# A change to a kernel

A Trainium2 kernel in raw Bass. Each change is traced through the code before it is run; then its result is given, and at the end why.

## The inputs

The reference program's inputs, by name, type and shape:

~~~text
x: float32 [6250, 256]
src: int32 [200000]
dst: int32 [200000]
edge_weight: float32 [200000]
node_vec: float32 [6250]
L0_gnn_gat_w: float32 [256, 256]
L0_gnn_gat_a_src: float32 [4, 64]
L0_gnn_gat_a_tgt: float32 [4, 64]
L0_gnn_gat_b: float32 [256]
L0_gnn_ln_local_g: float32 [256]
L0_gnn_ln_local_b: float32 [256]
L0_gnn_ln_global_g: float32 [256]
L0_gnn_ln_global_b: float32 [256]
L0_gnn_ln2_g: float32 [256]
L0_gnn_ln2_b: float32 [256]
L0_gnn_in_proj_w: float32 [512, 256]
L0_gnn_conv_w: float32 [256, 4]
L0_gnn_conv_b: float32 [256]
L0_gnn_x_proj_w: float32 [48, 256]
L0_gnn_dt_proj_w: float32 [256, 16]
L0_gnn_dt_proj_b: float32 [256]
L0_gnn_A_log: float32 [256, 16]
L0_gnn_D_param: float32 [256]
L0_gnn_out_proj_w: float32 [256, 256]
L0_gnn_wl: float32 [256, 256]
L0_gnn_wg: float32 [256, 256]
L0_gnn_ff1_w: float32 [512, 256]
L0_gnn_ff1_b: float32 [512]
L0_gnn_ff2_w: float32 [256, 512]
L0_gnn_ff2_b: float32 [256]
L0_ffn_Wg: float32 [256, 8]
L0_ffn_bg: float32 [8]
L0_ffn_W1: float32 [8, 256, 512]
L0_ffn_b1: float32 [8, 512]
L0_ffn_W2: float32 [8, 512, 256]
L0_ffn_b2: float32 [8, 256]
~~~

## The kernel

This version passes the check below. Parts that the changes do not touch are left out, as marked.

~~~python
from contextlib import ExitStack
import numpy as np
import concourse.bass as bass
from concourse import mybir
ALU = mybir.AluOpType
ACT = mybir.ActivationFunctionType
F32 = mybir.dt.float32
BF16 = mybir.dt.bfloat16
I32 = mybir.dt.int32
AX_X = mybir.AxisListType.X
RMAX = bass.bass_isa.ReduceOp.max
P = 128
N, D, E = 6250, 256, 200000
NT = -(-N // P)
NP = NT * P
LAST = N - (NT - 1) * P
TG = 7
KD = D // P
NH, FO = 4, 64
ROW = D + NH
SC = 512
NJ = SC // P
ES = -(-E // SC)
NQ = ES + NT - 1
QT = 4
EC = QT * P - (NT - 1)
GU = 4
SRC_HI, SRC_LO = NP // FO, FO
DC = 1564
DB = 34
NS, DR, CONV = 16, 16, 4
TC, RB = 224, 112
TS = TC // RB
# ... lines 34 to 37 left out
NE, HID = 8, 512
HT = HID // P
TOP = 2
RX = D + 1
PR = 2 * P
# ... lines 43 to 50 stand in the diff
def apart(eng, passed):
    eng.sem_inc(passed, 1)
def from_one(nc, *sems):
    for x in sems:
        nc.gpsimd.sem_inc(x, 1)
    nc.all_engine_barrier()
def from_sixteen(sp, w, dram, *sems):
    for n, x in enumerate(sems):
        sp.dma_start(dram["spare"][n], w["iota"][0:16, 0:16]).then_inc(x, 16)
    for x in sems:
        sp.wait_ge(x, 16)
class Slot:
    def __init__(self, i, n):
        self.i, self.n, self.number = i, n, i * BODY + n
    def __add__(self, slots):
        return Slot(self.i, self.n + slots)
    def __sub__(self, slots):
        return Slot(self.i, self.n - slots)
    def of(self, length):
        return self.i * (BODY // length) + self.n // length
class Steps:
    def __init__(self, eng, sem, i=0, per=0, first=1):
        self.eng, self.sem, self.i, self.per, self.n, self.first = eng, sem, i, per, 0, first
    def __call__(self, ins, wait=True):
        self.n += 1
        ins.then_inc(self.sem, 1)
# ... lines 77 to 79 left out
    def wait(self):
        self.eng.wait_ge(self.sem, self.first + self.i * self.per + self.n)
    def end(self):
        assert self.n == self.per, (self.sem, self.n, self.per)
def build(nc, a, out):
    ctx = ExitStack()
    with ctx:
        def keep(name, shape, dt=F32):
            return ctx.enter_context(nc.sbuf_tensor(name, shape, dt))
        held = []
        def sem(name):
            held.append(nc.alloc_semaphore(name=name))
            return held[-1]
        def stage(run, *more):
            run(nc, sem, w, *more)
# ... lines 95 to 98 left out
        w = {
            "iota": keep("iota", [P, 512]), "part": keep("part", [P, 1]), "ident": keep("ident", [P, P]),
            "before": keep("before", [P, P]), "ones": keep("ones", [P, P]),
            "score": keep("score", [P, NT, 2 * NH]),
            "rank": keep("rank", [P, NT], I32), "eps": keep("eps", [P, 1]),
        }
# ... lines 105 to 110 stand in the diff
            "routed_x": nc.dram_tensor("routed_x", [(NE * CAP + 1) * PR, RX], F32).ap(),
            "spare": nc.dram_tensor("spare", [TG, 16, 16], F32).ap(),
            "out": out,
        }
        stage(constants)
        with nc.sbuf_tensor("XN", [P, NT, D], F32) as XN:
            w.update(XN=XN)
            stage(project, a, dram)
# ... lines 119 to 125 stand in the diff
                    nc.sbuf_tensor("taken", [P, NE], F32) as taken, nc.sbuf_tensor("plan", [1, 2, EP], I32) as plan_of:
                w.update(W2=W2, taken=taken, plan=plan_of)
                stage(nodes, a, dram)
                stage(plan, dram)
                stage(experts, a, dram)
def constants(nc, sem, w):
    drawn, step = sem("iota_drawn"), sem("const_step")
    from_one(nc, drawn, step)
    with nc.sbuf_tensor("iota_i", [P, 512], I32) as iota_i, nc.sbuf_tensor("part_i", [P, 1], I32) as part_i, \
            nc.Block() as block:
        @block.gpsimd
        def _(pool):
            nc.gpsimd.iota(iota_i[:], pattern=[[1, 512]], base=0, channel_multiplier=0).then_inc(drawn, 1)
            nc.gpsimd.iota(part_i[:], pattern=[[1, 1]], base=0, channel_multiplier=1).then_inc(drawn, 1)
# ... lines 140 to 143 left out
            done(nc.vector.tensor_copy(w["iota"][:], iota_i[:]))
            done(nc.vector.tensor_copy(w["part"][:], part_i[:]))
            done(nc.vector.memset(w["ones"][:], 1.0))
            done(nc.vector.memset(w["eps"][:], EPS))
            done(nc.vector.tensor_scalar(w["ident"][:], w["iota"][:, 0:P], w["part"][:, 0:1], None, ALU.is_equal))
            done(nc.vector.tensor_scalar(w["before"][:], w["iota"][:, 0:P], w["part"][:, 0:1], None, ALU.is_lt))
def project(nc, sem, w, a, dram):
    loaded = [sem(f"x_loaded{j}") for j in range(TG)]
    w_loaded, scaled, stats, root = sem("gat_w_loaded"), sem("x_scaled"), sem("x_stats"), sem("x_root")
    turned, turned_sb, rows, rows_sb = sem("xn_turned"), sem("xn_turned_sb"), sem("proj_rows"), sem("proj_rows_sb")
    stored = [sem(f"table_stored{j}") for j in range(TG)]
    passed = sem("passed")
    wv, wv_sb, eps_set, kept = sem("score_weights"), sem("score_weights_sb"), sem("eps_set1"), sem("score_kept")
    with ExitStack() as ctx:
        sb = lambda n, s, t=F32: ctx.enter_context(nc.sbuf_tensor(n, s, t))
        ps = lambda n, s: ctx.enter_context(nc.psum_tensor(n, s, F32))
# ... lines 160 to 164 left out
        pT = [ps(f"px_pt{b}", [P, KD, P]) for b in range(2)]
# ... lines 166 to 172 left out
        def _(sp):
# ... lines 174 to 176 left out
            with sp.Fori(0, NT // TG) as i:
                for j in range(TG):
                    sp.wait_ge(scaled, 1 + i * TG)
# ... lines 180 to 211 left out
                nc.vector.tensor_copy(w["score"][:, bass.ds(i * TG, TG), :], TR[:, :, D:]).then_inc(kept, 1)
# ... lines 213 to 224 left out
        def _(pe):
# ... lines 226 to 232 left out
            with pe.Fori(0, NT // TG) as i:
                def turn(j):
                    pe.wait_ge(scaled, 1 + i * TG + j + 1)
                    pe.wait_ge(turned_sb, 1 + i * TG + max(j - 1, 0))
                    for k in range(KD):
                        mm = nc.tensor.transpose(pT[j % 2][:, k, :], XS[:, j, k * P:(k + 1) * P], w["ident"][:])
                    mm.then_inc(turned, 1)
# ... lines 240 to 261 left out
def degrees(nc, sem, w, a, dram):
    loaded, split, hot, hot_used, keyed, stored = (sem(f"deg_{n}") for n in (
        "loaded", "split", "hot", "hot_used", "keyed", "stored"))
    with ExitStack() as ctx:
        sb = lambda n, s, t=F32: ctx.enter_context(nc.sbuf_tensor(n, s, t))
        src, hi_i, lo_i = sb("dg_src", [P, DC], I32), sb("dg_hi", [P, DC], I32), sb("dg_lo", [P, DC], I32)
        hi, lo, iota = sb("dg_hif", [P, DC], BF16), sb("dg_lof", [P, DC], BF16), sb("dg_iota", [P, P], BF16)
# ... lines 269 to 288 left out
            done(nc.vector.tensor_copy(iota[:], w["iota"][:, 0:P]))
# ... lines 290 to 314 left out
def ranks(nc, sem, w, a, dram):
    loaded, turned, part, placed, stored, kept, blank, below, summed, one = (sem(f"rank_{n}") for n in (
        "loaded", "turned", "part", "placed", "stored", "kept", "blank", "below", "summed", "one"))
    with ExitStack() as ctx:
        sb = lambda n, s, t=F32: ctx.enter_context(nc.sbuf_tensor(n, s, t))
        KB, KC, less = sb("rk_kb", [P, NP]), sb("rk_kc", [P, NT]), sb("rk_less", [P, 2, NP], BF16)
        KR, pK = sb("rk_kr", [NT, P]), ctx.enter_context(nc.psum_tensor("rk_pk", [P, NT], F32))
        same, R, RF = sb("rk_same", [P, 2, P]), sb("rk_r", [P, NT, 3]), sb("rk_rf", [P, NT])
        ONE, after, ALL = sb("rk_one", [P, 1], BF16), sb("rk_after", [P, P]), sb("rk_all", [P, NT])
        pC = ctx.enter_context(nc.psum_tensor("rk_pc", [P, NT], F32))
        Z, ZR = sb("rk_blank", [RB, 2 * TS, D]), sb("rk_blank_row", [P, 2, RX])
# ... lines 326 to 338 left out
        def _(pe):
            pe.wait_ge(loaded, 32)
            nc.tensor.transpose(pK[:], KR[:], w["ident"][0:NT, 0:NT]).then_inc(turned, 1)
            pe.wait_ge(one, 2)
            nc.tensor.matmul(pC[:], less[:, 0, 0:P], less[:, 0, 0:NT], start=True, stop=False, skip_group_check=True)
            for t in range(1, NT):
# ... lines 345 to 348 left out
                mm.then_inc(summed, 1)
        @block.vector
        def _(dve):
            done = Steps(dve, part)
            nc.vector.memset(Z[:], 0.0).then_inc(blank, 1)
            nc.vector.memset(ZR[:, :, 0:D], 0.0).then_inc(blank, 1)
            for r in range(2):
                nc.vector.tensor_scalar(ZR[:, r, D:], w["part"][:], float(NP + r * P), None, ALU.add).then_inc(blank, 1)
            nc.vector.memset(R[:, 0, 0:1], 0.0)
            dve.wait_ge(loaded, 32)
            dve.wait_ge(turned, 1 + 1)
# ... lines 360 to 362 left out
            done(nc.vector.tensor_scalar(after[:], w["before"][:], -1.0, 1.0, ALU.mult, ALU.add))
            for t in range(NT):
                k = KC[:, t:t + 1]
                if t:
                    if t >= 2:
                        dve.wait_ge(summed, max(t - 2, 1))
# ... lines 369 to 372 left out
                done(nc.vector.scalar_tensor_tensor(same[:, 0], KB[:, t * P:(t + 1) * P], k, w["before"][:], ALU.is_le,
                                                    ALU.mult, accum_out=R[:, t, 1:2]), wait=False)
# ... lines 375 to 377 left out
            dve.wait_ge(below, NT - 1)
            done(nc.vector.tensor_reduce(RF[:], R[:], AX_X, ALU.add))
            done(nc.vector.tensor_scalar(ALL[:], w["iota"][:, 0:NT], -float(P), float(P * (NT - 1)), ALU.mult, ALU.add))
            done(nc.vector.tensor_tensor(RF[:], RF[:], ALL[:], ALU.add))
            dve.wait_ge(summed, NT - 1)
# ... lines 383 to 385 left out
        def _(pool):
            pool.wait_ge(placed, 1 + 1)
            for t in range(NT):
                pool.indirect_dma_start(
                    out=dram["sorted_x"], in_=w["XN"][:, t, :], in_offset=None,
                    out_offset=bass.IndirectOffsetOnAxis(ap=w["rank"][:, t:t + 1], axis=0)).then_inc(stored, 16)
            pool.wait_ge(stored, 16 * NT)
# ... lines 393 to 406 stand in the diff
        B = NT - 1
        VI, VF, TH = sb("pt_vi", [B, ES], I32), sb("pt_vf", [B, ES]), sb("pt_th", [B, 2])
        LE, BK, AT = sb("pt_le", [B, ES]), sb("pt_bk", [B, 1]), sb("pt_at", [B, 1])
        GE = sb("pt_ge", [B, QT * P])
# ... lines 411 to 416 stand in the diff
        from_one(nc, step, below, turned, picked, most, copied)
        block = ctx.enter_context(nc.Block())
        score, TSC = w["score"], w["tile_score"]
# ... lines 420 to 425 stand in the diff
            done(nc.vector.tensor_reduce(top[:], score[:, :, 0:NH].rearrange("p t h -> p h t"), AX_X, ALU.max))
            dve.wait_ge(loaded, 16)
            done(nc.vector.tensor_copy(VF[:], VI[:]))
            done(nc.vector.tensor_scalar(TH[:, 0:1], w["part"][0:B, 0:1], float(P), float(P), ALU.mult, ALU.add))
            done(nc.vector.tensor_scalar(LE[:], VF[:], TH[:, 0:1], 0.0, ALU.is_lt, ALU.add, accum_out=BK[:]))
            done(nc.vector.tensor_tensor(AT[:], BK[:], w["part"][0:B, 0:1], ALU.add))
            nc.vector.tensor_scalar(GE[:], w["iota"][0:B, :], AT[:, 0:1], None, ALU.is_gt).then_inc(below, 1)
            dve.wait_ge(turned, 1 + 1)
            done(nc.vector.tensor_copy(tile_of[:], pRow[:]))
            done(nc.vector.tensor_scalar(KC[:], pCol[:], -float(P), None, ALU.mult), wait=False)
            for t in range(QT):
                done(nc.vector.tensor_scalar(QC[:, t:t + 1], w["part"][:], float(t * P), None, ALU.add), wait=False)
            done.wait()
            done(nc.vector.tensor_tensor(CC[:], QC[:], pCol[:], ALU.subtract))
# ... lines 440 to 464 stand in the diff
            nc.tensor.matmul(pRow[:], w["ones"][0:B, 0:1], GE[:], start=True, stop=True)
            for t in range(QT):
                mm = nc.tensor.matmul(pCol[:, t:t + 1], GE[:, t * P:(t + 1) * P], w["ones"][0:B, 0:1], start=True,
# ... lines 468 to 478 stand in the diff
            pool.wait_ge(step, 1 + 1)
            nc.gpsimd.partition_all_reduce(top_all[:], top[:], P, RMAX).then_inc(most, 1)
            pool.wait_ge(picked, 1 + 1)
            for t in range(QT):
                for s_, name in ((0, "src"), (1, "dst")):
# ... lines 484 to 503 stand in the diff
        WO, CW, CB = sb("mb_wo", [P, KD, D]), sb("mb_cw", [P, KD, CONV]), sb("mb_cb", [P, KD])
        DTB, DP, A = sb("mb_dtb", [P, KD]), sb("mb_dp", [P, KD]), sb("mb_a", [P, KD, NS])
        AE, SEL = sb("mb_ae", [P, KD, NS]), sb("mb_sel", [3 * 2 * NS, 2 * NS, P], BF16)
        X, XT, XR = sb("mb_x", [RB, TS, D]), sb("mb_xt", [P, KD, TC]), sb("mb_xr", [P, KD, CONV - 1 + TC])
        XC, SZ, DT, U = (sb(f"mb_{n}", [P, 2, KD, TC]) for n in ("xc", "sz", "dt", "u"))
        CV, V, EX, LN, T1 = (sb(f"mb_{n}", [P, KD, TC]) for n in ("cv", "v", "ex", "ln", "t1"))
        MASK = sb("mb_mask", [P, KD, TC], I32)
        PARTS, MID = sb("mb_parts", [3 * 2 * NS, 2, TC], BF16), sb("mb_mid", [2 * NS, TC], BF16)
        REST = sb("mb_rest", [2 * NS, TC])
        DTR = sb("mb_dtr", [BX, TC])
# ... lines 514 to 520 stand in the diff
        ACC = w["ACC"]
        xs = dram["sorted_x"].rearrange("(c r p) d -> c p r d", p=RB, r=TS)
        ys = dram["sorted_y"].rearrange("(c r p) d -> c p r d", p=RB, r=TS)
        block = ctx.enter_context(nc.Block())
        early = lambda v, least: isinstance(v, int) and v < least
# ... lines 526 to 532 left out
        def _(pool):
            half = BODY // 2
            def fill(i, h):
                nc.gpsimd.tensor_copy(IX[:, h], srcT[:, bass.ds(i * BODY + h * half, half), :]).then_inc(s["index"], 1)
            def slot(S):
                b, q, h = S.n % (2 * GU), S.number, S.n // half
                if not early(q, 2 * GU):
                    pool.wait_ge(s["summed"], q - 2 * GU + 1)
# ... lines 541 to 545 left out
                if S.n % half == 0:
                    pool.wait_ge(s["index"], S.i * 2 + h + 1)
# ... lines 548 to 559 left out
        def _(sp):
            fold = lambda n: a[n].rearrange("(k p) n -> p k n", p=P)
            for dst, name in ((WI, "in_proj_wT"), (WP, "x_proj_wT"), (WO, "out_proj_wT"), (CW, "conv_w"), (A, "A_log")):
                sp.dma_start(dst[:], fold(name)).then_inc(s["weights"], 16)
            sp.dma_start(WD[2 * NS:, :], a["dt_proj_wT"]).then_inc(s["weights"], 16)
            for dst, name in ((CB, "conv_b"), (DTB, "dt_proj_b"), (DP, "D_param")):
                sp.dma_start(dst[:], a[name]).then_inc(s["weights"], 16)
            def load(c):
                if not early(c, 1):
                    sp.wait_ge(s["xT"], c)
                at = xs[bass.ds(c, 1)].rearrange("o p r d -> p (o r) d")
                sp.dma_start(X[:], at).then_inc(s["x"], 16)
# ... lines 572 to 585 stand in the diff
        @block.vector
        def _(dve):
            nc.vector.memset(ACC[:], 0.0).then_inc(s["cleared"], 1)
            nc.vector.memset(EM[:], -3e38).then_inc(s["cleared"], 1)
            for b in range(3):
                q = slice(b * 2 * NS, (b + 1) * 2 * NS)
                nc.vector.tensor_tensor(
# ... lines 593 to 628 stand in the diff
            def scale(p):
                q, n = p.number, p.n
                g, at = n // GU % 2, slice(n % GU * NJ, (n % GU + 1) * NJ)
                dve.wait_ge(s["weight"], p.of(GU) + 1)
                rows = G[g][:, at, 0:D].rearrange("p j (h f) -> p j h f", h=NH)
                nc.vector.tensor_tensor(rows, rows, G[g][:, at, D:].unsqueeze(3).to_broadcast([P, NJ, NH, FO]),
                                        ALU.mult).then_inc(s["scaled"], 1)
            def add(p):
                q = p.number
                k = dve.value_load(tile_of[0:1, bass.ds(q, 1)], min_val=0, max_val=NT - 1)
                at = ACC[:, bass.ds(k, 1), :].rearrange("p o d -> p (o d)")
# ... lines 640 to 646 stand in the diff
                if not early(m, 2):
                    dve.wait_ge(s["h"], (m - 1) * KD)
                nc.vector.tensor_tensor(dB[:, n % 2], U[:, n // NS % 2], pBC[n % 2][:, 0, :].unsqueeze(1).to_broadcast([P, KD, TC]),
                                        ALU.mult).then_inc(s["dB"], 1)
            def scan(p, k):
                m, n = p.number, p.n
                if k == 0:
                    dve.wait_ge(s["dB"], m + 1)
                    dve.wait_ge(s["dA"], m + 1)
                    if not early(m, 2):
                        dve.wait_ge(s["h0"], m - 1)
                nc.vector.tensor_tensor_scan(H[:, n % 2, k, :], dA[:, n % 2, k, :], dB[:, n % 2, k, :],
                                             H0[:, k, n % NS:n % NS + 1], ALU.mult, ALU.add).then_inc(s["h"], 1)
            def read_out(p):
                m, n = p.number, p.n
                dve.wait_ge(s["h"], (m + 1) * KD)
                if not early(m, 2):
# ... lines 664 to 670 stand in the diff
                elif at in (6, 7):
                    dve.wait_ge(s["in_sb"], c + 1)
                    for t in ((0, 1) if at == 6 else (2, 3)):
                        for k in range(KD):
# ... lines 675 to 682 left out
                elif at == 10:
# ... lines 684 to 687 left out
                    nc.vector.tensor_copy(MID[:], REST[:]).then_inc(s["bx_mid"], 1)
                elif at == 11:
                    dve.wait_ge(s["bx_mid"], c + 1)
                    nc.vector.tensor_tensor(PARTS[4 * NS:, b, :], REST[:], MID[:], ALU.subtract).then_inc(s["bx_lo"], 1)
# ... lines 692 to 724 left out
                dve.wait_ge(s["skip"], (c + 1) * KD)
                nc.vector.tensor_tensor(Y[:], Y[:], SZ[:, b], ALU.mult).then_inc(s["gated"], 1)
            def slot(S, last=False):
                n, c = S.n, S.of(NS)
# ... lines 729 to 760 stand in the diff
            run(dve, slot)
            slot(Slot(0, SLOTS), last=True)
            add(Slot(0, SLOTS - 2))
            add(Slot(0, SLOTS - 1))
            give_out(NC - 1, (NC - 1) % 2)
            dve.wait_ge(s["added"], SLOTS)
            nc.vector.tensor_reduce(top[:], EM[:].rearrange("p c h -> p h c"), AX_X, ALU.max).then_inc(s["top"], 1)
            dve.wait_ge(s["all"], 1)
        @block.scalar
# ... lines 770 to 781 stand in the diff
                    act.wait_ge(s["h"], (m - 1) * KD)
                for k in range(KD):
                    ins = nc.scalar.activation(dA[:, n % 2, k, :], DT[:, n // NS % 2, k, :], ACT.Exp,
                                               scale=A[:, k, n % NS:n % NS + 1])
                ins.then_inc(s["dA"], 1)
            def prepare(c, b, at):
                if at == 3:
                    act.wait_ge(s["xT"], c + 1)
                    nc.scalar.copy(XT[:], wide(pM[0])).then_inc(s["xT_sb"], 1)
                elif at == 5:
                    act.wait_ge(s["history"], c + 1)
                    act.wait_ge(s["in"], c + 1)
                    nc.scalar.copy(XR[:, :, CONV - 1:], wide(pM[1])).then_inc(s["in_sb"], 1)
# ... lines 795 to 802 left out
                elif at == 10:
                    act.wait_ge(s["bx"], c + 1)
                    nc.scalar.copy(PARTS[0:2 * NS, b, :], pM[1][0:2 * NS, 0:TC]).then_inc(s["bx_hi"], 1)
                    act.wait_ge(s["bx_rest"], c + 1)
                    nc.scalar.copy(DTR[2 * NS:, :], pM[1][2 * NS:BX, 0:TC]).then_inc(s["dt_row"], 1)
                    act.wait_ge(s["bx_mid"], c + 1)
                    nc.scalar.copy(PARTS[2 * NS:4 * NS, b, :], MID[:]).then_inc(s["bx_mid_sb"], 1)
                elif at == 11:
# ... lines 811 to 815 left out
                    nc.scalar.activation(LN[:], V[:], ACT.Abs).then_inc(s["abs"], 1)
                    act.wait_ge(s["abs"], c + 1)
                    nc.scalar.activation(EX[:], LN[:], ACT.Exp, scale=-1.0).then_inc(s["e"], 1)
                elif at == 12:
                    act.wait_ge(s["e"], c + 1)
                    nc.scalar.activation(LN[:], EX[:], ACT.Ln, bias=1.0).then_inc(s["ln"], 1)
                elif at == 14:
                    act.wait_ge(s["dt"], c + 1)
            def give_out(c, at):
                if at == 3:
                    act.wait_ge(s["o"], c + 1)
                    nc.scalar.copy(O[:], wide(pM[1])).then_inc(s["o_sb"], 1)
                elif at == 5:
                    act.wait_ge(s["oT"], c + 1)
                    if not early(c, 1):
                        act.wait_ge(s["stored"], c * 16)
                    nc.scalar.copy(OR[:], pM[0][0:RB, :].rearrange("p (r d) -> p r d", r=TS)).then_inc(s["oT_sb"], 1)
# ... lines 833 to 839 stand in the diff
                if not early(c, 1):
# ... lines 841 to 848 stand in the diff
            run(act, slot)
            give_out(NC - 1, 3)
            give_out(NC - 1, 5)
# ... lines 852 to 884 stand in the diff
                m, n = p.number, p.n
                if n % NS == 0:
                    pe.wait_ge(s["bx_mid_sb"], p.of(NS) + 1)
                    pe.wait_ge(s["bx_lo"], p.of(NS) + 1)
# ... lines 889 to 894 left out
            def sum_up(p):
                m, n = p.number, p.n
                pe.wait_ge(s["hc"], m + 1)
                if n % NS == 0 and not early(m, NS):
                    pe.wait_ge(s["skip"], p.of(NS) * KD)
                nc.tensor.matmul(pY[:], w["ident"][:], HC[:, n % 2], start=n % NS == 0,
                                 stop=n % NS == NS - 1).then_inc(s["y"], 1)
# ... lines 902 to 940 left out
            def give_out(c, at):
# ... lines 942 to 946 left out
                elif at == 4:
                    pe.wait_ge(s["o_sb"], c + 1)
                    pe.wait_ge(s["xT_sb"], c + 3)
                    for r in range(TS):
                        for k in range(KD):
                            mm = nc.tensor.transpose(pM[0][0:RB, r * D + k * P:r * D + (k + 1) * P],
                                                     O[:, k, r * RB:(r + 1) * RB], w["ident"][:])
                    mm.then_inc(s["oT"], 1)
# ... lines 955 to 962 stand in the diff
                if not early(S.number, 2):
                    gather_sums(S - 2)
# ... lines 965 to 974 stand in the diff
            run(pe, slot)
            sum_up(Slot(0, SLOTS - 1))
            gather_sums(Slot(0, SLOTS - 2))
            gather_sums(Slot(0, SLOTS - 1))
# ... lines 979 to 986 left out
def nodes(nc, sem, w, a, dram):
    s = {n: sem(f"nd_{n}") for n in (
# ... lines 989 to 993 left out
    with ExitStack() as ctx:
        sb = lambda n, s_, t=F32: ctx.enter_context(nc.sbuf_tensor(n, s_, t))
        ps = lambda n, s_: ctx.enter_context(nc.psum_tensor(n, s_, F32))
# ... lines 997 to 1004 left out
        Y = [sb(f"nd_y{b}", [P, TG, D]) for b in range(2)]
# ... lines 1006 to 1008 left out
        X = sb("nd_x", [P, TG, D])
# ... lines 1010 to 1014 left out
        RS, NB = [sb(f"nd_rs{n}", [P, TG]) for n in range(4)], [sb(f"nd_nb{n}", [P, TG]) for n in range(4)]
# ... lines 1016 to 1020 left out
        pT = [ps(f"nd_pt{b}", [P, 4 * P]) for b in range(2)]
        pG = [ps(f"nd_pg{b}", [P, 512]) for b in range(3)]
        pB = [ps(f"nd_pb{b}", [P, 2, D]) for b in range(2)]
        pS = ps("nd_ps", [P, 512])
# ... lines 1025 to 1027 left out
        rows = lambda t, i: t.rearrange("(g j p) d -> g p j d", p=P, j=TG)[i]
# ... lines 1029 to 1128 left out
                nc.vector.tensor_tensor(U[:], U[:], E[:], ALU.add).then_inc(s["added"], 1)
# ... lines 1130 to 1229 left out
            did(nc.vector.tensor_scalar(PRI[:], w["iota"][:, 0:NE], -1.0, float(NE), ALU.mult, ALU.add), wait=False)
            did(nc.vector.tensor_scalar(IDS[:], w["iota"][:, 0:TG], float(P), w["part"][:, 0:1], ALU.mult, ALU.add), wait=False)
# ... lines 1232 to 1234 left out
            did(nc.vector.tensor_scalar(BM[:], w["before"][:], -1.0, None, ALU.add), wait=False)
# ... lines 1236 to 1275 left out
        def _(act):
            def turn_in(i, part):
                for c, (k, src, t) in enumerate(chunks):
# ... lines 1279 to 1286 left out
                    nc.scalar.activation((HLT, HAT)[src][:, k, t * 512:t * 512 + n], pT[u % 2][:, 0:n], ACT.Identity,
                                         bias=b[:, k:k + 1], scale=g[:, k:k + 1]).then_inc(s["turned_sb"], 1)
# ... lines 1289 to 1303 left out
            def second_norm(i, u):
# ... lines 1305 to 1307 left out
                for j in pairs[u]:
                    ins = nc.scalar.activation(U2[i % 2][:, j, 0:D], X[:, j, :], ACT.Identity, bias=NB[3][:, j:j + 1],
                                               scale=RS[3][:, j:j + 1])
# ... lines 1311 to 1320 left out
            def global_norm(i):
                wait(act, "global_stats", i + 1)
                for j in range(TG):
                    ins = nc.scalar.activation(Y[i % 2][:, j, :], Y[i % 2][:, j, :], ACT.Identity, bias=NB[1][:, j:j + 1],
                                               scale=RS[1][:, j:j + 1])
# ... lines 1326 to 1330 left out
            def out_norm(i):
                root(2, slice(0, TG), "out_var", i + 1, "out_root")
                wait(act, "out_stats", i + 1)
                for j in range(TG):
                    ins = nc.scalar.activation(V[:, j, :], V[:, j, :], ACT.Identity, bias=NB[2][:, j:j + 1],
                                               scale=RS[2][:, j:j + 1])
# ... lines 1337 to 1341 left out
            nc.scalar.activation(SL[:], w["tile_score"][:, :, NH:2 * NH], ACT.Exp, bias=M1[:, 0:1], scale=-1.0
                                 ).then_inc(s["slack"], 1)
# ... lines 1344 to 1379 left out
        def _(pe):
# ... lines 1381 to 1444 left out
                        mm = nc.tensor.transpose(pT[n % 2][:, at:at + P], U2[i % 2][:, j, k * P:(k + 1) * P], w["ident"][:])
                mm.then_inc(s["turned"], 1)
            def score(i, u):
# ... lines 1448 to 1487 left out
def plan(nc, sem, w, dram):
    step, blank, ends, stored = sem("pl_step"), sem("pl_blank"), sem("pl_ends"), sem("pl_stored")
    with ExitStack() as ctx:
        sb = lambda n, s, t=F32: ctx.enter_context(nc.sbuf_tensor(n, s, t))
        Z = sb("pl_blank_row", [P, 2, RX])
# ... lines 1493 to 1504 left out
                nc.vector.tensor_scalar(Z[:, r, D:], w["part"][:], float(NP + r * P), None, ALU.add).then_inc(blank, 1)
            done(nc.vector.tensor_scalar(J[:], w["iota"][0:1, 0:CAP], float(PR), None, ALU.mult), wait=False)
            done(nc.vector.scalar_tensor_tensor(CNT[:], w["iota"][0:1, 0:NE], -float(CAP * PR), taken, ALU.mult, ALU.add))
# ... lines 1508 to 1515 left out
            done(nc.vector.scalar_tensor_tensor(BK[:], EO[:], float(CAP), w["iota"][0:1, 0:EP], ALU.mult, ALU.add))
# ... lines 1517 to 1529 left out
def experts(nc, sem, w, a, dram):
    s = {n: sem(f"ex_{n}") for n in ("xT", "xT_sb", "h", "gelu", "y", "y_sb", "noted", "node", "passed", "b2", "asked")}
    loaded, weights = [sem(f"ex_loaded{b}") for b in range(2)], [sem(f"ex_weights{b}") for b in range(2)]
    stored = [sem(f"ex_stored{b}") for b in range(2)]
    with ExitStack() as ctx:
        sb = lambda n, s_, t=F32: ctx.enter_context(nc.sbuf_tensor(n, s_, t))
        ps = lambda n, s_: [ctx.enter_context(nc.psum_tensor(f"{n}{b}", s_, F32)) for b in range(2)]
        X, XT = sb("ex_x", [P, 2, 2, RX]), sb("ex_xt", [P, 2, KD, PR])
        B2 = sb("ex_b2", [P, NE, D])
        W1, B1 = sb("ex_w1", [P, 2, KD, HID]), sb("ex_b1", [P, 2, HT])
        G, Y = sb("ex_g", [P, 2, HT, PR]), sb("ex_y", [P, 2, 2, D])
        NODE, TO = sb("ex_node", [P, 2, 2]), sb("ex_to", [P, 2, 2], I32)
        pX, pH, pY = ps("ex_px", [P, KD, PR]), ps("ex_ph", [P, HT, PR]), ps("ex_py", [P, 2, D])
# ... lines 1543 to 1589 left out
                        mm = nc.tensor.transpose(pX[b][:, k, r * P:(r + 1) * P], X[:, b, r, k * P:(k + 1) * P], w["ident"][:])
# ... lines 1591 to 1687 left out
def layout(i):
# ... lines 1689 to 1691 left out
    dst = np.concatenate([f(i["dst"]), np.full(pad_e, NP - 1, np.int32)])
# ... lines 1693 to 1730 left out
~~~

## The check

Each version is built for the chip and then run in the instruction-level simulator with its race detector on. The run must end, and the outputs must be finite and agree with the reference within bounds. A version can fail by a data race, a semaphore race, a deadlock, NaN or inf, wrong values, a read of memory that it has not written, or a refusal by the build. The simulator fills memory that was never written with NaN and refuses most reads of bytes that still belong to an earlier tile.

## Change 1, to the kernel above

~~~diff
--- before.py
+++ after.py
@@ -43,8 +43,9 @@
 EP = TOP * NT // 2 + NE - 1
 EP += EP % 2
 CAP = -(-(NP + PR) // PR)
-BIG = 1e30
+BIG = 2.0 ** 100
 EPS = 1e-5
+SPREAD = 3 * 2 * NH + 1
 NG = NT // TG
 GW = TG * P
 HW = GW // 2
@@ -105,6 +106,7 @@
         dram = {
             "table": nc.dram_tensor("table", [NP, ROW], F32).ap(),
             "degree": nc.dram_tensor("degree_keys", [NP], F32).ap(),
+            "dst_rows": nc.dram_tensor("dst_rows", [QT * P, SC], BF16).ap(),
             "xn": nc.dram_tensor("xn", [NP, D], F32).ap(),
             "sorted_x": nc.dram_tensor("sorted_x", [NP + 2 * TC, D], F32).ap(),
             "sorted_y": nc.dram_tensor("sorted_y", [NP, D], F32).ap(),
@@ -119,7 +121,7 @@
             stage(degrees, a, dram)
             stage(ranks, a, dram)
         with nc.sbuf_tensor("ACC", [P, NT, ROW], F32) as ACC, nc.sbuf_tensor("emax", [P, NH], F32) as emax, \
-                nc.sbuf_tensor("tile_score", [P, NT, 3 * NH], F32) as tile_score:
+                nc.sbuf_tensor("tile_score", [P, NT, 2 * NH], F32) as tile_score:
             w.update(ACC=ACC, emax=emax, tile_score=tile_score)
             stage(layers, a, dram)
             with nc.sbuf_tensor("W2", [P, NE, HT, D], F32) as W2, \
@@ -393,14 +395,14 @@
 def layers(nc, sem, w, a, dram):
     with ExitStack() as ctx:
         sb = lambda n, s, t=F32: ctx.enter_context(nc.sbuf_tensor(n, s, t))
-        srcT, dstT = sb("eg_src", [P, QT * P, NJ], I32), sb("eg_dst", [P, QT * P, NJ])
+        srcT, parts = sb("eg_src", [P, QT * P, NJ], I32), sb("eg_parts", [P, NT, SPREAD], BF16)
         tile_of = sb("eg_tile", [1, QT * P], I32)
-        pair_tables(nc, sem, w, a, srcT, dstT, tile_of)
-        both_loops(nc, sem, w, a, dram, srcT, dstT, tile_of)
-def pair_tables(nc, sem, w, a, srcT, dstT, tile_of):
+        pair_tables(nc, sem, w, a, dram, srcT, parts, tile_of)
+        both_loops(nc, sem, w, a, dram, srcT, parts, tile_of)
+def pair_tables(nc, sem, w, a, dram, srcT, parts, tile_of):
     loaded, step, below, turned, gathered, picked, most = (sem(f"pt_{n}") for n in (
         "loaded", "step", "below", "turned", "gathered", "picked", "most"))
-    copied = sem("pt_copied")
+    copied, rowed, stored = sem("pt_copied"), sem("pt_rowed"), sem("pt_stored")
     with ExitStack() as ctx:
         sb = lambda n, s, t=F32: ctx.enter_context(nc.sbuf_tensor(n, s, t))
         ps = lambda n, s: ctx.enter_context(nc.psum_tensor(n, s, F32))
@@ -411,6 +413,7 @@
         KC, CC, CI = sb("pt_kc", [P, QT]), sb("pt_cc", [P, QT]), sb("pt_ci", [P, QT], I32)
         QC = sb("pt_qc", [P, QT])
         GI, GF = sb("pt_gi", [P, 2, QT, SC], I32), sb("pt_gf", [P, 2, QT, SC])
+        DR_, REST = sb("pt_rows", [P, QT, SC], BF16), sb("pt_rest", [P, NT, 2 * NH])
         top, top_all = sb("pt_top", [P, NH]), sb("pt_topa", [P, NH])
         pRow, pCol = ps("pt_prow", [1, QT * P]), ps("pt_pcol", [P, QT])
         pT = [ps(f"pt_pt{b}", [P, NJ, P]) for b in range(4)]
@@ -420,6 +423,9 @@
         @block.sync
         def _(sp):
             sp.dma_start(VI[:], a["last_dst"].partition_broadcast(B)).then_inc(loaded, 16)
+            sp.wait_ge(rowed, QT)
+            sp.dma_start(dram["dst_rows"].rearrange("(t p) e -> p t e", p=P), DR_[:]).then_inc(stored, 16)
+            sp.wait_ge(stored, 16)
         @block.vector
         def _(dve):
             done = Steps(dve, step)
@@ -440,25 +446,27 @@
             nc.vector.tensor_copy(CI[:], CC[:]).then_inc(picked, 1)
             dve.wait_ge(most, 1 + 1)
             done(nc.vector.tensor_copy(TSC[:, :, 0:NH], score[:, :, NH:]), wait=False)
-            done(nc.vector.tensor_tensor(TSC[:, :, 2 * NH:], score[:, :, NH:],
+            done(nc.vector.tensor_tensor(REST[:, :, 0:NH], score[:, :, NH:],
                                          top_all[:].unsqueeze(1).to_broadcast([P, NT, NH]), ALU.add))
-            done(nc.vector.scalar_tensor_tensor(TSC[:, :, NH:2 * NH], TSC[:, :, 2 * NH:], 0.2, TSC[:, :, 2 * NH:],
+            done(nc.vector.scalar_tensor_tensor(TSC[:, :, NH:], REST[:, :, 0:NH], 0.2, REST[:, :, 0:NH],
                                                 ALU.mult, ALU.max))
-            done(nc.vector.memset(TSC[:, :, 2 * NH:], BIG))
-            done(nc.vector.tensor_scalar(TSC[:, NT - 1, 2 * NH:], w["part"][:].to_broadcast([P, NH]), float(LAST), BIG,
-                                         ALU.is_lt, ALU.mult))
+            done(nc.vector.tensor_copy(parts[:, :, 0:2 * NH], TSC[:]))
+            done(nc.vector.tensor_tensor(REST[:], TSC[:], parts[:, :, 0:2 * NH], ALU.subtract))
+            done(nc.vector.tensor_copy(parts[:, :, 2 * NH:4 * NH], REST[:]))
+            done(nc.vector.tensor_tensor(REST[:], REST[:], parts[:, :, 2 * NH:4 * NH], ALU.subtract))
+            done(nc.vector.tensor_copy(parts[:, :, 4 * NH:6 * NH], REST[:]))
+            done(nc.vector.memset(parts[:, :, 6 * NH:], BIG))
+            done(nc.vector.tensor_scalar(parts[:, NT - 1, 6 * NH:], w["part"][:], float(LAST), BIG, ALU.is_lt, ALU.mult))
             for t in range(QT):
                 dve.wait_ge(gathered, 2 * 16 * (QT))
                 done(nc.vector.tensor_copy(GF[:, 0, t, :], GI[:, 0, t, :]), wait=False)
                 done(nc.vector.tensor_copy(GF[:, 1, t, :], GI[:, 1, t, :]))
-                done(nc.vector.tensor_scalar(GF[:, 1, t, :], GF[:, 1, t, :], KC[:, t:t + 1], None, ALU.add))
+                nc.vector.tensor_scalar(DR_[:, t, :], GF[:, 1, t, :], KC[:, t:t + 1], None, ALU.add).then_inc(rowed, 1)
             nc.vector.tensor_copy(TH[:, 1:2], TH[:, 0:1]).then_inc(copied, 1)
             for t in range(QT):
-                for s_, dst in ((0, srcT), (1, dstT)):
-                    m = 2 * t + s_
-                    dve.wait_ge(turned, 1 + 2 + m)
-                    nc.vector.tensor_copy(dst[:, t * P:(t + 1) * P, :].rearrange("p q j -> p j q"),
-                                          pT[m % 4][:]).then_inc(copied, 1)
+                dve.wait_ge(turned, 1 + 2 + t)
+                nc.vector.tensor_copy(srcT[:, t * P:(t + 1) * P, :].rearrange("p q j -> p j q"), pT[t % 4][:]
+                                      ).then_inc(copied, 1)
         @block.tensor
         def _(pe):
             pe.wait_ge(below, 1 + 1)
@@ -468,11 +476,9 @@
                                       stop=True, skip_group_check=True)
             mm.then_inc(turned, 1)
             pe.wait_ge(copied, 1 + 1)
-            for m in range(2 * QT):
-                if m >= 4:
-                    pe.wait_ge(copied, 1 + m - 2)
+            for t in range(QT):
                 for j in range(NJ):
-                    mm = nc.tensor.transpose(pT[m % 4][:, j, :], GF[:, m % 2, m // 2, j * P:(j + 1) * P], w["ident"][:])
+                    mm = nc.tensor.transpose(pT[t % 4][:, j, :], GF[:, 0, t, j * P:(j + 1) * P], w["ident"][:])
                 mm.then_inc(turned, 1)
         @block.gpsimd
         def _(pool):
@@ -484,20 +490,23 @@
                     pool.indirect_dma_start(
                         out=GI[:, s_, t, :], out_offset=None, in_=a[name].rearrange("(c e) -> c e", e=SC),
                         in_offset=bass.IndirectOffsetOnAxis(ap=CI[:, t:t + 1], axis=0)).then_inc(gathered, 16)
-def both_loops(nc, sem, w, a, dram, srcT, dstT, tile_of):
+def both_loops(nc, sem, w, a, dram, srcT, parts, tile_of):
     s = {n: sem(f"fl_{n}") for n in (
-        "cleared", "index", "hot", "turned", "turned_sb", "spread", "logit", "shifted", "weight", "scaled", "summed",
+        "cleared", "index", "dst", "away", "hot", "turned", "turned_sb", "spread", "logit", "shifted", "weight", "scaled", "summed",
         "added", "top", "all", "passed",
         "weights", "set", "rate", "x", "xT", "xT_sb", "in", "in_sb", "z_in", "z_sb", "history", "tap", "conv", "xc",
         "bx", "bx_hi", "bx_rest", "bx_mid", "bx_mid_sb", "bx_lo", "dt_row", "dt_in", "v", "abs", "e", "ln", "series",
         "dt", "u", "BC", "dA", "dB", "h", "h0", "hc", "y", "skip", "gated", "o", "o_sb", "oT", "oT_sb", "stored")}
     gathered = [sem(f"fl_gathered{g}") for g in range(2 * GU)]
+    brought = [sem(f"fl_dst{g}") for g in range(4)]
     with ExitStack() as ctx:
         sb = lambda n, s_, t=F32: ctx.enter_context(nc.sbuf_tensor(n, s_, t))
         ps = lambda n, s_: ctx.enter_context(nc.psum_tensor(n, s_, F32))
         IX = sb("el_ix", [P, 2, BODY // 2, NJ], I32)
         G = [sb(f"el_g{g}", [P, GU * NJ, ROW]) for g in range(2)]
-        OH, OHT = sb("el_oh", [P, 2 * GU, NJ, P]), sb("el_oht", [P, 2, NJ, P])
+        OH, OHT = sb("el_oh", [P, 2 * GU, NJ, P]), sb("el_oht", [P, 2, SC], BF16)
+        DST, AWAY = sb("el_dst", [P, 4, SC], BF16), sb("el_away", [P, SC], BF16)
+        LESS, I16, S8 = sb("el_less", [P, 1]), sb("el_ident", [P, P], BF16), sb("el_s8", [P, GU * NJ, 2 * NH])
         Z, L, DM, Q, EM = (sb(f"el_{n}", [P, GU * NJ, NH]) for n in ("z", "l", "dm", "q", "em"))
         top = sb("el_top", [P, NH])
         WI, WP, WD = sb("mb_wi", [P, KD, 2 * D]), sb("mb_wp", [P, KD, BX]), sb("mb_wd", [BX, D])
@@ -514,7 +523,9 @@
         dA, dB, H, HC = (sb(f"mb_{n}", [P, 2, KD, TC]) for n in ("dA", "dB", "h", "hc"))
         H0 = sb("mb_h0", [P, KD, NS])
         Y, O, OR = sb("mb_y", [P, KD, TC]), sb("mb_o", [P, KD, TC]), sb("mb_or", [RB, TS, D])
-        pT, pX, pS = ps("fl_pt", [P, NJ, P]), ps("fl_px", [P, GU * NJ, 3 * NH]), ps("fl_ps", [P, ROW])
+        pT = ctx.enter_context(nc.psum_tensor("fl_pt", [P, 2 * NJ, P], BF16))[:, 0:NJ, :]
+        pX, pS = ps("fl_px", [P, 512]), ps("fl_ps", [P, 512])[:, 0:ROW]
+        pX = pX[:, 0:GU * NJ * SPREAD].rearrange("p (c s) -> p c s", s=SPREAD)
         pBC = [ps(f"fl_pbc{b}", [P, 2, TC]) for b in range(2)]
         pY, pM = ps("fl_py", [P, KD, TC]), [ps(f"fl_pm{b}", [P, 512]) for b in range(2)]
         wide = lambda t: t[:, 0:KD * TC].rearrange("p (k t) -> p k t", k=KD)
@@ -572,14 +583,22 @@
             def store(c):
                 sp.wait_ge(s["oT_sb"], c + 1)
                 sp.dma_start(ys[bass.ds(c, 1)].rearrange("o p r d -> p (o r) d"), OR[:]).then_inc(s["stored"], 16)
+            def rows(p):
+                if not early(p.number, 4):
+                    sp.wait_ge(s["away"], p.number - 3)
+                sp.dma_start(DST[:, p.n % 4, :], dram["dst_rows"][bass.ds(p.number, 1), :].rearrange("o e -> (o e)"
+                             ).partition_broadcast(P)).then_inc(brought[p.n % 4], 16)
             def slot(S):
                 c, at = S.of(NS), S.n % NS
+                rows(S + 4)
                 if at == 2:
                     load(c + 2)
                 if at == 6 and not early(c, 1):
                     store(c - 1)
             load(0)
             load(1)
+            for u in range(4):
+                rows(Slot(0, u))
             run(sp, slot)
             store(NC - 1)
             sp.wait_ge(s["stored"], 16 * NC)
@@ -593,36 +612,34 @@
                     SEL[q], w["part"][q, 0:1].unsqueeze(2).to_broadcast([2 * NS, 2 * NS, P]),
                     w["iota"][q, q].unsqueeze(2).to_broadcast([2 * NS, 2 * NS, P]), ALU.is_equal).then_inc(s["set"], 1)
             nc.vector.memset(H0[:], 0.0).then_inc(s["set"], 1)
+            nc.vector.tensor_scalar(LESS[:], w["part"][:], -1.0, None, ALU.mult).then_inc(s["set"], 1)
+            nc.vector.tensor_copy(I16[:], w["ident"][:]).then_inc(s["set"], 1)
             nc.vector.memset(XR[:], 0.0).then_inc(s["set"], 1)
             dve.wait_ge(s["rate"], 1)
             nc.vector.tensor_scalar(A[:], AE[:], -1.0, None, ALU.mult).then_inc(s["set"], 1)
             dve.wait_ge(s["cleared"], 2)
-            dve.wait_ge(s["set"], 6)
-            def hot(p):
-                q, n = p.number, p.n
-                if not early(q, 2 * GU):
-                    dve.wait_ge(s["summed"], q - 2 * GU + 1)
-                nc.vector.tensor_tensor(
-                    OH[:, n % (2 * GU)], w["iota"][:, 0:P].unsqueeze(1).to_broadcast([P, NJ, P]),
-                    dstT[:, bass.ds(q, 1), :].rearrange("p o j -> p (o j)").unsqueeze(2).to_broadcast([P, NJ, P]),
-                    ALU.is_equal).then_inc(s["hot"], 1)
+            dve.wait_ge(s["set"], 8)
             def logits(p):
                 q, n = p.number, p.n
                 g, grp = n // GU % 2, p.of(GU)
                 dve.wait_ge(s["spread"], q + GU)
                 for u in range(GU):
                     dve.wait_ge(gathered[g * GU + u], p.of(2 * GU) * 16 * NJ + 16 * NJ)
-                nc.vector.tensor_tensor(Z[:], G[g][:, :, D:], pX[:, :, 0:NH], ALU.add).then_inc(s["logit"], 1)
+                nc.vector.tensor_reduce(S8[:], pX[:, :, 0:6 * NH].rearrange("p c (s v) -> p c v s", v=2 * NH), AX_X, ALU.add
+                                        ).then_inc(s["logit"], 1)
                 yield
-                dve.wait_ge(s["logit"], grp * 4 + 1)
+                dve.wait_ge(s["logit"], grp * 5 + 1)
+                nc.vector.tensor_tensor(Z[:], G[g][:, :, D:], S8[:, :, 0:NH], ALU.add).then_inc(s["logit"], 1)
+                yield
+                dve.wait_ge(s["logit"], grp * 5 + 2)
                 nc.vector.scalar_tensor_tensor(L[:], Z[:], 0.2, Z[:], ALU.mult, ALU.max).then_inc(s["logit"], 1)
                 yield
-                dve.wait_ge(s["logit"], grp * 4 + 2)
-                nc.vector.tensor_tensor(DM[:], L[:], pX[:, :, NH:2 * NH], ALU.subtract).then_inc(s["logit"], 1)
-                nc.vector.scalar_tensor_tensor(Q[:], pX[:, :, 2 * NH:], -BIG, L[:], ALU.add, ALU.add
-                                               ).then_inc(s["logit"], 1)
+                dve.wait_ge(s["logit"], grp * 5 + 3)
+                nc.vector.tensor_tensor(DM[:], L[:], S8[:, :, NH:], ALU.subtract).then_inc(s["logit"], 1)
+                nc.vector.scalar_tensor_tensor(Q[:], pX[:, :, 6 * NH:].to_broadcast([P, GU * NJ, NH]), -BIG, L[:], ALU.add,
+                                               ALU.add).then_inc(s["logit"], 1)
                 yield
-                dve.wait_ge(s["logit"], grp * 4 + 4)
+                dve.wait_ge(s["logit"], grp * 5 + 5)
                 nc.vector.tensor_scalar(DM[:], DM[:], 0.0, None, ALU.min).then_inc(s["shifted"], 1)
                 nc.vector.tensor_tensor(EM[:], EM[:], Q[:], ALU.max)
                 yield
@@ -640,7 +657,7 @@
                 if not early(q, 1):
                     dve.wait_ge(s["added"], q)
                 dve.wait_ge(s["summed"], q + 1)
-                nc.vector.tensor_tensor(at, at, pS[:], ALU.add).then_inc(s["added"], 1)
+                nc.vector.tensor_tensor(at, at, pS, ALU.add).then_inc(s["added"], 1)
             def inflow(p):
                 m, n = p.number, p.n
                 dve.wait_ge(s["BC"], m + 1)
@@ -664,7 +681,6 @@
                     dve.wait_ge(s["y"], m - 1)
                 nc.vector.tensor_tensor(HC[:, n % 2], H[:, n % 2], pBC[n % 2][:, 1, :].unsqueeze(1).to_broadcast([P, KD, TC]),
                                         ALU.mult).then_inc(s["hc"], 1)
-                nc.vector.tensor_copy(H0[:, :, n % NS], H[:, n % 2, :, TC - 1]).then_inc(s["h0"], 1)
             def prepare(c, b, at):
                 if at == 5:
                     nc.vector.tensor_copy(XR[:, :, 0:CONV - 1], XR[:, :, TC:TC + CONV - 1]).then_inc(s["history"], 1)
@@ -729,32 +745,29 @@
                 at, b = n % NS, n // NS % 2
                 if at == 1 and not early(c, 1) and not last:
                     give_out(c - 1, 1 - b)
-                if not last:
-                    hot(S + GU)
                 if not early(S.number, 1):
                     read_out(S - 1)
-                parts = logits(S) if n % GU == 0 and not last else None
-                if parts:
-                    next(parts)
+                steps = logits(S) if n % GU == 0 and not last else None
+                if steps:
+                    next(steps)
                 if not last:
                     scan(S, 0)
-                if parts:
-                    next(parts)
+                if steps:
+                    next(steps)
                 if not last:
                     scan(S, 1)
-                if parts:
-                    next(parts)
+                if steps:
+                    next(steps)
                 if not early(S.number, 3):
                     add(S - 3)
-                if parts:
-                    next(parts)
+                if steps:
+                    next(steps)
+                    next(steps)
                 if not early(S.number, 1):
                     scale(S - 1)
                 if not last:
                     prepare(c + 1, 1 - b, at)
                     inflow(S + 1)
-            for u in range(GU):
-                hot(Slot(0, u))
             for at in range(NS):
                 prepare(0, 0, at)
             inflow(Slot(0, 0))
@@ -770,12 +783,27 @@
         def _(act):
             act.wait_ge(s["weights"], 144)
             nc.scalar.activation(AE[:], A[:], ACT.Exp).then_inc(s["rate"], 1)
+            def one_hot(p):
+                q, n = p.number, p.n
+                act.wait_ge(brought[n % 4], p.of(4) * 16 + 16)
+                if not early(q, 1):
+                    act.wait_ge(s["hot"], q)
+                nc.scalar.activation(AWAY[:], DST[:, n % 4, :], ACT.Abs, bias=LESS[:, 0:1]).then_inc(s["away"], 1)
+                if not early(q, 2):
+                    act.wait_ge(s["turned"], q - 1)
+                    act.wait_ge(s["spread"], q - 1)
+                act.wait_ge(s["away"], q + 1)
+                nc.scalar.activation(OHT[:, n % 2, :], AWAY[:], ACT.Relu, bias=1.0, scale=-1.0).then_inc(s["hot"], 1)
             def keep_turned(p):
                 q, n = p.number, p.n
                 act.wait_ge(s["turned"], q + 1)
-                if not early(q, 2):
-                    act.wait_ge(s["spread"], q - 1)
-                nc.scalar.copy(OHT[:, n % 2], pT[:]).then_inc(s["turned_sb"], 1)
+                if not early(q, 2 * GU):
+                    act.wait_ge(s["summed"], q - 2 * GU + 1)
+                nc.scalar.copy(OH[:, n % (2 * GU)], pT).then_inc(s["turned_sb"], 1)
+            def keep_last(p):
+                m, n = p.number, p.n
+                act.wait_ge(s["h"], (m + 1) * KD)
+                nc.scalar.copy(H0[:, :, n % NS], H[:, n % 2, :, TC - 1]).then_inc(s["h0"], 1)
             def decay(p):
                 m, n = p.number, p.n
                 if not early(m, 2):
@@ -833,7 +861,10 @@
             def slot(S):
                 n, c = S.n, S.of(NS)
                 at, b = n % NS, n // NS % 2
-                keep_turned(S + GU)
+                if not early(S.number, 1):
+                    keep_last(S - 1)
+                one_hot(S + GU)
+                keep_turned(S + (GU - 1))
                 if n % GU == 0:
                     act.wait_ge(s["shifted"], S.of(GU) + 1)
                     nc.scalar.activation(G[n // GU % 2][:, :, D:], DM[:], ACT.Exp).then_inc(s["weight"], 1)
@@ -841,8 +872,10 @@
                     give_out(c - 1, at)
                 prepare(c + 1, 1 - b, at)
                 decay(S + 1)
-            for u in range(GU):
-                keep_turned(Slot(0, u))
+            one_hot(Slot(0, 0))
+            for u in range(1, GU):
+                one_hot(Slot(0, u))
+                keep_turned(Slot(0, u - 1))
             for at in range(NS):
                 prepare(0, 0, at)
             decay(Slot(0, 0))
@@ -852,33 +885,34 @@
         @block.tensor
         def _(pe):
             pe.wait_ge(s["weights"], 144)
-            pe.wait_ge(s["set"], 6)
+            pe.wait_ge(s["set"], 8)
             def turn(p):
                 q, n = p.number, p.n
                 pe.wait_ge(s["hot"], q + 1)
                 if not early(q, 1):
                     pe.wait_ge(s["turned_sb"], q)
                 for j in range(NJ):
-                    mm = nc.tensor.transpose(pT[:, j, :], OH[:, n % (2 * GU), j, :], w["ident"][:])
+                    mm = nc.tensor.transpose(pT[:, j, :], OHT[:, n % 2, j * P:(j + 1) * P], I16[:])
                 mm.then_inc(s["turned"], 1)
             def spread(p):
                 q, n = p.number, p.n
-                pe.wait_ge(s["turned_sb"], q + 1)
+                pe.wait_ge(s["hot"], q + 1)
                 if n % GU == 0 and not early(q, GU):
-                    pe.wait_ge(s["logit"], p.of(GU) * 4)
+                    pe.wait_ge(s["logit"], p.of(GU) * 5)
                 k = pe.value_load(tile_of[0:1, bass.ds(q, 1)], min_val=0, max_val=NT - 1)
                 for j in range(NJ):
-                    mm = nc.tensor.matmul(pX[:, n % GU * NJ + j, :], OHT[:, n % 2, j, :],
-                                          w["tile_score"][:, bass.ds(k, 1), :].rearrange("p o c -> p (o c)"),
+                    mm = nc.tensor.matmul(pX[:, n % GU * NJ + j, :], OHT[:, n % 2, j * P:(j + 1) * P],
+                                          parts[:, bass.ds(k, 1), :].rearrange("p o c -> p (o c)"),
                                           start=True, stop=True, skip_group_check=True)
                 mm.then_inc(s["spread"], 1)
             def gather_sums(p):
                 q, n = p.number, p.n
                 pe.wait_ge(s["scaled"], q + 1)
+                pe.wait_ge(s["turned_sb"], q + 1)
                 if not early(q, 1):
                     pe.wait_ge(s["added"], q)
                 for j in range(NJ):
-                    mm = nc.tensor.matmul(pS[:], OH[:, n % (2 * GU), j, :], G[n // GU % 2][:, n % GU * NJ + j, :],
+                    mm = nc.tensor.matmul(pS, OH[:, n % (2 * GU), j, :], G[n // GU % 2][:, n % GU * NJ + j, :],
                                           start=j == 0, stop=j == NJ - 1)
                 mm.then_inc(s["summed"], 1)
             def copies(p):
@@ -955,8 +989,8 @@
             def slot(S):
                 n, c = S.n, S.of(NS)
                 at, b = n % NS, n // NS % 2
+                turn(S + (GU - 1))
                 spread(S + (GU - 1))
-                turn(S + GU)
                 copies(S + 1)
                 if not early(S.number, 1):
                     sum_up(S - 1)
@@ -965,10 +999,9 @@
                 if not early(c, 1):
                     give_out(c - 1, at)
                 prepare(c + 1, 1 - b, at)
-            turn(Slot(0, 0))
-            for u in range(1, GU):
+            for u in range(GU - 1):
                 turn(Slot(0, u))
-                spread(Slot(0, u - 1))
+                spread(Slot(0, u))
             for at in range(NS):
                 prepare(0, 0, at)
             copies(Slot(0, 0))
~~~

### Trace

1. Hunks in order.
   - Constants: `BIG` becomes 2^100 and `SPREAD` = 25.
   - DRAM gains `dst_rows` [512, 512] BF16. `tile_score` shrinks to 8 columns.
   - `layers`/`pair_tables`: `dstT` goes, `parts` [P, 49, 25] BF16 comes, with semaphores `rowed` and `stored`.
   - Pair tables: `DR_` and `REST` are new, sync stores `DR_`, and the vector queue splits scores into three BF16 parts. PE transposes only the source indices.
   - `both_loops`: semaphores `dst`, `away` and `brought[4]`; tiles `DST`, `AWAY`, `LESS`, `I16`, `S8`; BF16 `OHT`; a BF16 `pT` bank; and `pX` and `pS` as bank slices.
   - Sync adds `rows`. Vector drops `hot`, raises `set` to 8 and `logit` to 5 per group, and loses the `H0` copy.
   - Scalar adds `one_hot` and `keep_last`, and `keep_turned` now fills `OH`. PE transposes `OHT` and runs `spread` from it.

2. Who writes `dst_rows` before the loops read it? `DR_[:, t, :]` is written with `.then_inc(rowed, 1)` four times. Sync has `wait_ge(rowed, QT)` with QT = 4, stores, then `wait_ge(stored, 16)`. The later loads are issued from the same sync queue after that wait. Row t*128+p matches `"(t p) e -> p t e"`. Closed.

3. Do the pair-table counts agree? `turned` starts at 1 and is 2 after `pCol`. Transpose t makes it 3+t, which matches `1 + 2 + t`. The four `pT` buffers serve t = 0..3, so none is reused. PE waits `copied` at 2, which the copy after every awaited `GF` conversion raises. These agree.

4. Are the split and the mask exact? Each BF16 copy is followed by `done(...)` with its wait, and `REST` is subtracted only after it. 2^100 is exact in BF16, so valid rows give BIG - BIG = 0. `DR_` holds destination minus tile base. Values 0..127 are exact in BF16, and larger ones round to values that stay outside. `Relu(1 - |d - p|)` is therefore 1 or 0. `tile_score` columns NH to 2*NH still hold what `nodes` reads.

5. PSUM banks: `pT` is 8*128*2 = 2048 bytes, `pX` and `pS` are 2048 each, two `pBC` are 1792 each, `pY` is 1792, and two `pM` are 2048 each. That is eight banks, as the Trainium skill's PSUM page gives. `pX` uses 16*25 = 400 columns of 512. A BF16 transpose into BF16 PSUM is a legal form with unit step and even runs. SBUF loses 8192 bytes of `dstT` and 2048 of `OHT` against about 2450 + 4096 + 1024 + 256 + 512 + 4 new, so no growth.

6. The `DST` ring: `rows(4)` waits `away >= 1`, which is the read of slot 0 done. A middle trip q = 40 waits `away >= 37`, which is read 36 done. Each of the four buffers has its own `brought` semaphore, and `one_hot` waits `p.of(4) * 16 + 16`, so q = 0 needs 16 and q = 4 needs 32. One DMA is in flight per semaphore. Closed.

7. Could the new scalar/PE cycle deadlock? Prologue: `one_hot(0)`, `one_hot(1)`, `keep_turned(0)` waits `turned >= 1`, which PE gives by `turn(0)`. `one_hot(2)` waits `turned >= 1` and `spread >= 1`, both from PE's first pair. `turn(1)` waits `turned_sb >= 1`. At slot S, `one_hot(S+4)` waits `turned >= S+3`, raised by PE's `turn(S+2)` in slot S-1. `keep_turned(S+3)` waits `summed >= S-4`, already met by the `gather_sums` of earlier slots. At S = 1, PE's `spread(4)` waits `logit >= 5`, raised in vector slot 0. No cycle appears.

8. `logit` counts: reduce 1, Z 2, L 3, DM and Q 5. The waits at +1, +2, +3 and +5 match, and the six `next` calls reached in a slot are enough for the printed yields, since `next` advances in the same order as before with one more. The lines after the last yield are left out.

9. `H0`: `keep_last(m)` waits `h >= (m+1)*KD`, so scan m has read the old value. Scan m waits `h0 >= m-1`, so copy m-2 of `H[n % 2]` has finished before that half is overwritten, and the value needed from m-16 is in place. Closed.

10. `set` increments: three for `SEL`, then `H0`, `LESS`, `I16`, `XR` and `A`, making eight. Vector and PE both wait for 8. PE's `I16` read is thus ordered.

11. Who orders `LESS` before its first read? The writer is the vector line `tensor_scalar(LESS[:], w["part"][:], -1.0, ...)`, with `set` as its signal. The reader is scalar: `nc.scalar.activation(AWAY[:], DST[:, n % 4, :], ACT.Abs, bias=LESS[:, 0:1])`. Before `one_hot(Slot(0, 0))` the scalar queue has only `wait_ge(s["weights"], 144)`, the `AE` activation, and `wait_ge(brought[0], 16)`. At q = 0, `early(q, 1)` skips the wait on `hot`. The printed prologue runs from `decay(S + 1)` directly into `one_hot(Slot(0, 0))`, with no line left out.

12. Is there an indirect order? `weights` comes from sync DMAs, and none of them waits on vector in the printed lines. `brought[0]` comes from `rows(Slot(0, 0))`, where `early(0, 4)` skips the wait. `rate` runs from scalar to vector, and vector waits on it only after writing `LESS`; that is the wrong direction. No path leads from the vector write to the scalar read.

13. Timing by hand: vector first clears `ACC`, 49*260 = 12740 elements per partition. At one element per cycle and 0.96 GHz (the Trainium skill, VectorE: DVE Perf Modes) that is about 13 us. Three `SEL` comparisons of 4096 elements follow, about 4 us each or more. Scalar may have its weights and `DST` well before then, so `LESS` can be read first. The pair is unordered on every schedule. A NaN is possible but less certain.

14. Weighing: the rings, banks and counts close, while `LESS` has a write on vector and a read on scalar with no semaphore between. The forecast is a data race on `LESS`, reported in the loop's prologue. A stale or never-written read, or NaN, is the lesser alternative from the same cause.

Verdict before the run: it fails with a data race (chance of passing: 6 in 100).

### Result

The version deadlocked.

~~~text
DeadlockException: Deadlock detected!
simulate(): machine quiescent with 19 timeline(s) still parked — deadlock:
  core 0 I-2816: parked on SemWait { wait: SyncWait { sync_type: semaphore, id: 122, ant_name: Some("fl_summed"), wait_mode: sem_ge_imm, wait_value: Some(1), wait_reg: None }, receive_overhead_ns: 8 }
  core 0 I-3716: parked on SemWait { wait: SyncWait { sync_type: semaphore, id: 131, ant_name: Some("fl_xT"), wait_mode: sem_ge_imm, wait_value: Some(1), wait_reg: None }, receive_overhead_ns: 0 }
  core 0 I-4116: parked on SemWait { wait: SyncWait { sync_type: semaphore, id: 134, ant_name: Some("fl_in_sb"), wait_mode: sem_ge_imm, wait_value: Some(1), wait_reg: None }, receive_overhead_ns: 7 }
  core 0 I-7082: parked on SemWait { wait: SyncWait { sync_type: semaphore, id: 178, ant_name: Some("fl_dst0"), wait_mode: sem_ge_imm, wait_value: Some(16), wait_reg: None }, receive_overhead_ns: 8 }
  core 0 I-8486: parked on SemWait { wait: SyncWait { sync_type: semaphore, id: 114, ant_name: Some("fl_hot"), wait_mode: sem_ge_imm, wait_value: Some(1), wait_reg: None }, receive_overhead_ns: 29 }
[cut]
~~~

## Trying a fix

The message, cut after five of its 19 timelines, shows a ring that crosses queues. `fl_xT` >= 1 is the sync wait in `load(1)`; `fl_dst0` >= 16 is scalar's wait in `one_hot(Slot(0, 0))`; `fl_hot` >= 1 is PE's in `turn(Slot(0, 0))`. PE first raises `xT` in `prepare(0, 0, at)`, likely on a left-out line, behind that turn. The turn needs scalar's `hot`, scalar needs row 0, and sync issues `rows(Slot(0, 0))` only after `load(1)`. The `fl_in_sb` and `fl_summed` waits follow from it. The new `rows` loop placed below `load(1)` set it off. The first four rows wait for nothing, so issuing them ahead of `load(1)` breaks the ring and keeps the `X` guard. Step 11's unordered `LESS` needs a scalar wait on `set` as well.

~~~diff
--- before.py
+++ after.py
@@ -597,7 +597,7 @@
                     store(c - 1)
             load(0)
-            load(1)
             for u in range(4):
                 rows(Slot(0, u))
+            load(1)
             run(sp, slot)
             store(NC - 1)
@@ -784,4 +784,5 @@
             act.wait_ge(s["weights"], 144)
             nc.scalar.activation(AE[:], A[:], ACT.Exp).then_inc(s["rate"], 1)
+            act.wait_ge(s["set"], 8)
             def one_hot(p):
                 q, n = p.number, p.n
~~~

Row 0 now lands without `xT`, so `hot`, `turned` and then PE's `prepare` can run, and `load(1)` is released. Later, `rows(6)` is issued before `load(2)`, enough for PE's `turn(6)` in slot 3. The wait for `set` at 8 orders `LESS`; it follows the `rate` increment that vector needs for `A`, so it adds no cycle. A second fault in the left-out lines, or wrong values the deadlock hid, remains the main risk. Chance of passing: 80 in 100.

The patched version passed the check.

The run confirms that the deadlock is gone and that nothing it hid fails the check; the patched version was not run on a chip. The patch cures the fault. "Step 11's unordered `LESS`" is false for the failing version, where PE's wait on `set` stands ahead of the work that raises `fl_xT`, and row 0 waits for `fl_xT`. The PE line that raises `fl_xT` is left out; that it stands behind `turn(Slot(0, 0))` is borne out by the pass, since the added wait on `set` cannot end this deadlock and the reordered loads are the only other edit. The wait on `set` is needed once `rows` moves; no run tested that hunk alone. `LESS` is the fifth increment, so 8 asks for slightly more.

## Why change 1 failed

The deciding rule is in the code: a wait on a queue holds everything behind it. The Trainium skill, "Debugging Trainium Hangs", names unsatisfiable semaphore waits as a cause of hangs, so a chip would hang too (not run). Before the change, `load(1)` ended the sync prologue too, but vector raised `hot` from the resident `dstT`, so `turn` needed nothing that sync issues behind `load(1)`.

The trace in hindsight. Step 7 went wrong. It closed with "No cycle appears" after following only scalar, PE and vector, and took `brought` as given. Step 6 traced `rows(4)` and later trips but never placed `rows(Slot(0, 0))` behind `load(1)`. Step 12 noted that `early(0, 4)` skips the wait inside `rows` and overlooked `sp.wait_ge(s["xT"], c)` ahead of it.

Step 13's claim that scalar may have `DST` early is false, since that DMA is never issued. Its "so `LESS` can be read first" falls with that. Step 14 therefore ranked first a read that this version never reaches, and its "with no semaphore between" is false too, by the path given next.

Step 11 is right that scalar has no wait of its own for `LESS`, but step 12's "No path leads" and step 13's "unordered on every schedule" are false for this version. PE waits for `set` at 8 before the work that raises `fl_xT`, and `brought[0]` lies behind sync's wait on `fl_xT`, so the read stands behind the write. Moving `rows` ahead of `load(1)` removes that path. The patched version adds `act.wait_ge(s["set"], 8)` before `one_hot`, which orders the read again.

Step 8 counted six `next` calls; the slot prints five, which match the five yields. It also said that lines after the last yield are left out; none are, since `def scale` follows that yield directly.

To carry over. When a change makes a producer depend on a DMA newly added to an existing queue, follow the chain back through every wait issued ahead of that DMA on its queue, not only through the waits of the new ring.
